# Graph attention layers, then multi-head causal attention over product-key memory rows

A Trainium2 kernel in raw Bass, and a series of changes to it. Each change is traced through the code, then its result is given.

After two graph-attention layers the kernel runs eight heads over sixteen 128-row tiles. The first and last head are unrolled and the six between run in a `Fori` loop on the vector, scalar and tensor engines. For each tile the tensor and scalar engines form queries and key scores in PSUM bank 0, the vector engine selects 16 memory rows, the Pool queue gathers them into a four-slot `ring`, and the vector engine sums them with softmax weights into `kv`. The tensor engine then transposes keys, forms causal scores in banks 4 to 7, multiplies probabilities with values and projects through bank 1, and the vector engine adds the result to `xs`. Counting semaphores, most of them decremented after a wait, order the engines, and `dve_done` orders dependent vector instructions among themselves.

## The inputs

The reference program's inputs, by name, type and shape:

~~~text
x: float32 [2048, 128]
adj: int32 [2048, 2048]
L0_gnn_W_gcn: float32 [127, 127]
L0_gnn_W_att: float32 [128, 128]
L0_gnn_a_att: float32 [256, 1]
L0_ffn_weight: float32 [128, 128]
L0_ffn_bias: float32 [128]
L1_gnn_W: float32 [128, 128]
L1_gnn_a: float32 [256, 1]
L1_ffn_Wq_pk: float32 [128, 1024]
L1_ffn_pk_keys: float32 [2, 128, 8, 64]
L1_ffn_Wq: float32 [128, 1024]
L1_ffn_keys_table: float32 [131072, 128]
L1_ffn_values_table: float32 [131072, 128]
L1_ffn_Wo: float32 [1024, 128]
~~~

## The kernel

This version passes the check below. Parts that the changes do not touch are left out, as marked.

~~~python
from contextlib import ExitStack
import concourse.bass as bass
from concourse import mybir
F32 = mybir.dt.float32
BF16 = mybir.dt.bfloat16
I32 = mybir.dt.int32
U32 = mybir.dt.uint32
ALU = mybir.AluOpType
ACT = mybir.ActivationFunctionType
X = mybir.AxisListType.X
P = 128
N = 2048
T = N // P
D = 128
G = 4
GT = T // G
GC = N // G
HEADS = 8
NKEY = 128
TOPK = 16
DK = D // 2
NKV = NKEY * NKEY
QSCALE = float(D) ** -0.5
LN_EPS = 1e-5
MASK_FILL = -9e15
CAUSAL_FILL = -1e30
LOWEST = -3.0e38
ARC_MIN = 1.0 + 1e-7
MIN_NORM = 1e-15
LNS_EPS = 1e-8
ALPHA = 0.2
RING = 4
STAIRS = [(0, 1, 16), (1, 1, 8), (2, 2, 5), (4, 4, 3), (8, 8, 1)]
NCAND = sum(n * w for _, n, w in STAIRS)
class Count:
    def __init__(self):
        self.n = 0
    def one(self):
        self.n += 1
        return 1
def build(nc, x_d, adj_d, wg_d, watt_d, aatt_d, wffn_d, bffn_d, wgat_d, agat_d, wpkq_d, pkk_d, table_d, wo_d, out_d):
    with ExitStack() as ctx:
        def sb(name, shape, dt=F32):
            return ctx.enter_context(nc.sbuf_tensor(name, shape, dt))
        def sem(name):
            return ctx.enter_context(nc.semaphore(name))
        ps = ctx.enter_context(nc.psum_tensor("ps", [P, 8, 512], F32))
# ... lines 48 to 61 left out
        maskb = ring[:, :, :, :].rearrange("p r k c -> p (r k c)").bitcast(BF16).rearrange("p (t n) -> p t n", t=T)
        kv = work[:, 0:2 * N].rearrange("p (t c) -> p t c", t=T)
        kT = work[:, 2 * N:3 * N]
        prob = work[:, 3 * N:5 * N].rearrange("p (s n) -> p s n", s=2)
        ident = sb("ident", [P, P])
        causal = sb("causal", [P, P])
        ones = sb("ones", [P, P])
# ... lines 69 to 78 left out
        stats = sb("stats", [P, T, 6])
        mv = sb("mv", [P, T, 2])
        sc = sb("sc", [P, 24, T])
        s1 = sb("s1", [P, T])
        mrow = sb("mrow", [P, T])
        mq = sb("mq", [P, T])
        nb = sb("nb", [P, T])
        mm = sb("mm", [P, T])
        rsum = sb("rsum", [P, T])
        rinv = sb("rinv", [P, T])
        wpkq = sb("wpkq", [P, 2 * D])
        keyd = sb("keyd", [P, 2 * NKEY])
        wo = sb("wo", [P, D])
        qpk = sb("qpk", [P, P])
        qT = sb("qT", [P, 8, P])
        sim = sb("sim", [P, 2, 2 * NKEY])
        simr = sb("simr", [P, 2, NKEY])
        pos = sb("pos", [P, 2, TOPK], U32)
        half = sb("half", [P, 2, 2, TOPK])
        cand = sb("cand", [P, 2, NCAND])
        candr = sb("candr", [P, NCAND])
        best = sb("best", [P, 2, TOPK])
        bpos = sb("bpos", [P, TOPK], U32)
        bposf = sb("bposf", [P, TOPK])
        pick = sb("pick", [P, TOPK, NCAND])
        rowf = sb("rowf", [P, TOPK])
        rows = sb("rows", [P, RING, TOPK], U32)
        nbest = sb("nbest", [P, 2])
        wexp = sb("wexp", [P, 2, TOPK])
        wsum = sb("wsum", [P, 2])
        wrec = sb("wrec", [P, 2])
        wgt = sb("wgt", [P, 4, TOPK])
        hoff = sb("hoff", [P, 1])
        acc = sb("acc", [P, 2, 2, 2 * D])
        nmax = sb("nmax", [P, 2])
        psum_row = sb("psum_row", [P, 4])
        prec = sb("prec", [P, 4])
        oT = sb("oT", [P, P])
        in_x, in_w, in_wg, in_adj = sem("in_x"), sem("in_w"), sem("in_wg"), [sem(f"in_adj{i}") for i in range(3)]
        const_pool = sem("const_pool")
        wg_zero, const_ok, sign_ok = sem("wg_zero"), sem("const_ok"), sem("sign_ok")
        staged_free, dve_done, act_done = sem("staged_free"), sem("dve_done"), sem("act_done")
        to_act, from_act = sem("to_act"), sem("from_act")
        rows_ready, tr_full, tr_sb = sem("rows_ready"), sem("tr_full"), sem("tr_sb")
        mm_full, mm_read, prep_sb = sem("mm_full"), sem("mm_read"), sem("prep_sb")
        abs_ready, sgn_ready, sgn_full, sgn_sb = sem("abs_ready"), sem("sgn_ready"), sem("sgn_full"), sem("sgn_sb")
        t_ready, v_ready, lr_ready = sem("t_ready"), sem("v_ready"), sem("lr_ready")
        p_ready, p_used, pt_full, pt_sb = sem("p_ready"), sem("p_used"), sem("pt_full"), sem("pt_sb")
# ... lines 127 to 130 left out
        head_in, head_used, wo_in, wo_used = sem("head_in"), sem("head_used"), sem("wo_in"), sem("wo_used")
        qp_full, qp_sb, sim_full, sim_sb, bank0_free = sem("qp_full"), sem("qp_sb"), sem("sim_full"), sem("sim_sb"), sem("bank0_free")
        best_ready, wexp_ready, rows_full = sem("best_ready"), sem("wexp_ready"), sem("rows_full")
        gathered, slot_free = [sem(f"gathered{i}") for i in range(RING)], sem("slot_free")
        kv_full, kt_full, kt_sb = sem("kv_full"), sem("kt_full"), sem("kt_sb")
        s_full, nmax_full, prob_full = sem("s_full"), sem("nmax_full"), sem("prob_full")
        ot_full, ot_sb, proj_full, bank1_free = sem("ot_full"), sem("ot_sb"), sem("proj_full"), sem("bank1_free")
        out_ready, out_done = sem("out_ready"), sem("out_done")
# ... lines 139 to 146 left out
            def load_head(h):
                sp.dma_start(wpkq[:, :], wpkq_d[h]).then_inc(head_in, 16)
                sp.dma_start(keyd[0:DK, 0:NKEY], pkk_d[h, 0:DK, :]).then_inc(head_in, 16)
                sp.dma_start(keyd[DK:2 * DK, NKEY:2 * NKEY], pkk_d[h, DK:2 * DK, :]).then_inc(head_in, 16)
# ... lines 151 to 167 left out
        def _(pool):
            nc.gpsimd.memset(wg[:, :], 0.0).then_inc(wg_zero, 1)
            nc.gpsimd.memset(keyd[:, :], 0.0).then_inc(const_pool, 1)
            nc.gpsimd.memset(ident[:, :], 0.0).then_inc(const_pool, 1)
            nc.gpsimd.memset(causal[:, :], 0.0).then_inc(const_pool, 1)
            nc.gpsimd.memset(hoff[:, :], 0.0).then_inc(const_pool, 1)
            pool.wait_ge(const_pool, 4)
            nc.gpsimd.affine_select(out=ident[:, :], in_=ident[:, :], compare_op=ALU.not_equal, fill=1.0,
                                    base=0, pattern=[[-1, P]], channel_multiplier=1).then_inc(const_pool, 1)
            nc.gpsimd.affine_select(out=causal[:, :], in_=causal[:, :], compare_op=ALU.is_ge, fill=CAUSAL_FILL,
                                    base=0, pattern=[[-1, P]], channel_multiplier=1).then_inc(const_pool, 1)
            nc.gpsimd.iota(iota[:, :], pattern=[[1, NCAND]], base=0, channel_multiplier=0,
                           allow_small_or_imprecise_dtypes=True).then_inc(const_pool, 1)
            pool.wait_ge(const_pool, 7)
            nc.gpsimd.memset(ones[:, :], 1.0).then_inc(const_ok, 1)
            def gather(t):
                pool.wait_ge(rows_full, 1)
                pool.sem_inc(rows_full, -1)
                pool.wait_ge(slot_free, 1)
                pool.sem_inc(slot_free, -1)
                for k in range(TOPK):
                    nc.gpsimd.indirect_dma_start(
                        ring[:, t % RING, k, :], None, table_d,
                        bass.IndirectOffsetOnAxis(ap=rows[:, t % RING, k:k + 1], axis=0),
                    ).then_inc(gathered[t % RING], 16)
# ... lines 193 to 196 left out
        def _(dve):
            v = nc.vector
            c = Count()
            S = [sc[:, i, :] for i in range(24)]
            def bc(a, w):
                return a.unsqueeze(2).to_broadcast([P, T, w])
            def ask():
                dve.wait_ge(from_act, 1)
                dve.sem_inc(from_act, -1)
# ... lines 206 to 229 left out
            def square_sum(out, a, buf):
                v.tensor_tensor(buf[:, :, 1:D], a[:, :, 1:D], a[:, :, 1:D], ALU.mult).then_inc(dve_done, c.one())
                dve.wait_ge(dve_done, c.n)
                v.tensor_reduce(out, buf[:, :, 1:D], X, ALU.add).then_inc(dve_done, c.one())
                dve.wait_ge(dve_done, c.n)
# ... lines 235 to 331 left out
            def collect(t):
                dve.wait_ge(hp_full, 1)
                dve.sem_inc(hp_full, -1)
                v.reciprocal(rinv[:, t:t + 1], rsum[:, t:t + 1]).then_inc(dve_done, c.one())
                dve.wait_ge(dve_done, c.n)
                v.tensor_scalar(u[:, t, :], ps[:, t % 2, 0:D], rinv[:, t:t + 1], None, ALU.mult).then_inc(dve_done, c.one())
                dve.wait_ge(dve_done, c.n)
                dve.sem_inc(hp_free, 1)
            def attend(layer):
                for t in range(T):
                    masked(layer, t)
                    if t >= 3:
                        collect(t - 3)
                for t in range(T - 3, T):
                    collect(t)
                dve.wait_ge(p_used, 3)
                dve.sem_inc(p_used, -3)
            def elu():
                v.tensor_scalar(xnf, uf, 0.0, None, ALU.min).then_inc(to_act, 1)
                ask()
                v.scalar_tensor_tensor(hBf, xnf, -1.0, uf, ALU.add, ALU.max).then_inc(dve_done, c.one())
                dve.wait_ge(dve_done, c.n)
# ... lines 354 to 431 left out
            def find_start(t):
                s = t % 2
                dve.wait_ge(sim_sb, 1)
                dve.sem_inc(sim_sb, -1)
                dve.sem_inc(bank0_free, 1)
                for p in range(2):
                    v.max(half[:, p, 0, 0:8], sim[:, s, p * NKEY:(p + 1) * NKEY]).then_inc(dve_done, c.one())
            def find_replace(t):
                s = t % 2
                for p in range(2):
                    one = sim[:, s, p * NKEY:(p + 1) * NKEY]
                    v.match_replace(simr[:, p, :], half[:, p, 0, 0:8], one, LOWEST).then_inc(dve_done, c.one())
                for p in range(2):
                    one = sim[:, s, p * NKEY:(p + 1) * NKEY]
                    v.max_index(pos[:, p, 0:8], half[:, p, 0, 0:8], one).then_inc(dve_done, c.one())
            def find_second(t):
                for p in range(2):
                    v.max(half[:, p, 0, 8:16], simr[:, p, :]).then_inc(dve_done, c.one())
            def find_index(t):
                for p in range(2):
                    v.max_index(pos[:, p, 8:16], half[:, p, 0, 8:16], simr[:, p, :]).then_inc(dve_done, c.one())
            def find_rows(t):
                v.tensor_copy(half[:, 0, 1, :], pos[:, 0, :]).then_inc(dve_done, c.one())
                v.tensor_scalar(half[:, 1, 1, :], pos[:, 1, :], float(NKEY), hoff[:, 0:1], ALU.mult, ALU.add).then_inc(dve_done, c.one())
            def find_pairs(t):
                at = 0
                for i0, n, w in STAIRS:
                    out = cand[:, :, at:at + n * w].rearrange("p c (i j) -> p c i j", i=n)
                    first = half[:, 0, :, i0:i0 + n].unsqueeze(3).to_broadcast([P, 2, n, w])
                    second = half[:, 1, :, 0:w].unsqueeze(2).to_broadcast([P, 2, n, w])
                    v.tensor_tensor(out, first, second, ALU.add).then_inc(dve_done, c.one())
                    at += n * w
            def find_best(t):
                v.max(best[:, t % 2, 0:8], cand[:, 0, :]).then_inc(dve_done, c.one())
            def find_best_replace(t):
                v.match_replace(candr[:, :], best[:, t % 2, 0:8], cand[:, 0, :], LOWEST).then_inc(dve_done, c.one())
                v.max_index(bpos[:, 0:8], best[:, t % 2, 0:8], cand[:, 0, :]).then_inc(dve_done, c.one())
                v.tensor_scalar(nbest[:, t % 2:t % 2 + 1], best[:, t % 2, 0:1], -1.0, None, ALU.mult).then_inc(dve_done, c.one())
            def find_best_second(t):
                v.max(best[:, t % 2, 8:16], candr[:, :]).then_inc(best_ready, 1)
            def find_best_index(t):
                v.max_index(bpos[:, 8:16], best[:, t % 2, 8:16], candr[:, :]).then_inc(dve_done, c.one())
            def look_up_1(t):
                v.tensor_copy(bposf[:, :], bpos[:, :]).then_inc(dve_done, c.one())
            def look_up_2(t):
                v.tensor_tensor(pick[:, :, :], bposf[:, :].unsqueeze(2).to_broadcast([P, TOPK, NCAND]),
                                     iota[:, :].unsqueeze(1).to_broadcast([P, TOPK, NCAND]), ALU.is_equal).then_inc(dve_done, c.one())
            def look_up_3(t):
                v.tensor_tensor(pick[:, :, :], pick[:, :, :],
                                     cand[:, 1, :].unsqueeze(1).to_broadcast([P, TOPK, NCAND]), ALU.mult).then_inc(dve_done, c.one())
            def look_up_4(t):
                v.tensor_reduce(rowf[:, :], pick[:, :, :], X, ALU.add).then_inc(dve_done, c.one())
            def look_up_5(t):
                v.tensor_copy(rows[:, t % RING, :], rowf[:, :]).then_inc(rows_full, 1)
            def weigh(t):
                dve.wait_ge(wexp_ready, 1)
                dve.sem_inc(wexp_ready, -1)
                v.reciprocal(wrec[:, t % 2:t % 2 + 1], wsum[:, t % 2:t % 2 + 1]).then_inc(dve_done, c.one())
                dve.wait_ge(dve_done, c.n)
                v.tensor_scalar(wgt[:, t % 4, :], wexp[:, t % 2, :], wrec[:, t % 2:t % 2 + 1], None, ALU.mult).then_inc(dve_done, c.one())
            def find_all(t):
                for f in (find_start, find_replace, find_second, find_index, find_rows, find_pairs, find_best,
                          find_best_replace):
                    f(t)
                    dve.wait_ge(dve_done, c.n)
                find_best_second(t)
                v.tensor_copy(bposf[:, 0:8], bpos[:, 0:8]).then_inc(dve_done, c.one())
                dve.wait_ge(dve_done, c.n)
                find_best_index(t)
                dve.wait_ge(dve_done, c.n)
                for f in (look_up_1, look_up_2, look_up_3, look_up_4):
                    f(t)
                    dve.wait_ge(dve_done, c.n)
                look_up_5(t)
            def sum_rows(t, k):
                row, w = ring[:, t % RING, k, :], wgt[:, t % 4, k:k + 1]
                a = acc[:, t % 2, k % 2, :]
                if k < 2:
                    v.tensor_scalar(a, row, w, None, ALU.mult).then_inc(dve_done, c.one())
                else:
                    v.scalar_tensor_tensor(a, row, w, a, ALU.mult, ALU.add).then_inc(dve_done, c.one())
                return c.n
            def score_max(t):
                dve.wait_ge(s_full, 1)
                dve.sem_inc(s_full, -1)
                v.reduce_max(nmax[:, t % 2:t % 2 + 1],
                             ps[:, 4:8, :].rearrange("p b n -> p (b n)")[:, 0:(t + 1) * P], X,
                             negate=True).then_inc(nmax_full, 1)
            def add_out(t):
                dve.wait_ge(proj_full, 1)
                dve.sem_inc(proj_full, -1)
                v.reciprocal(prec[:, t % 4:t % 4 + 1], psum_row[:, t % 4:t % 4 + 1]).then_inc(dve_done, c.one())
                dve.wait_ge(dve_done, c.n)
                if t == T - 1:
                    dve.sem_inc(wo_used, 1)
                v.scalar_tensor_tensor(xs[:, t, :], ps[:, 1, P:2 * P], prec[:, t % 4:t % 4 + 1], xs[:, t, :],
                                       ALU.mult, ALU.add).then_inc(bank1_free, 1)
            def add_sums(t):
                v.tensor_tensor(kv[:, t, :], acc[:, t % 2, 0, :], acc[:, t % 2, 1, :], ALU.add).then_inc(kv_full, 1)
            def step(h, t, first, last):
                a = (t + 2) % T
                find = not (last and t >= T - 2)
                prev = not (first and t == 0)
                if t == T - 2 and find:
                    v.tensor_scalar(hoff[:, :], hoff[:, :], float(NKV), None, ALU.add).then_inc(dve_done, c.one())
                if find:
                    find_start(a)
                dve.wait_ge(dve_done, c.n)
                if find:
                    find_replace(a)
                dve.wait_ge(gathered[t % RING], h * (16 * TOPK * (T // RING)) + 16 * TOPK * (t // RING + 1))
                sum_rows(t, 0)
                n1 = sum_rows(t, 1)
                if not (first and t < 2):
                    add_out((t - 2) % T)
                if t == 1:
                    add_sums(0)
                dve.wait_ge(dve_done, n1 - 2)
                if find:
                    find_second(a)
                dve.wait_ge(dve_done, n1 - 1)
                n2 = sum_rows(t, 2)
                dve.wait_ge(dve_done, n1)
                n3 = sum_rows(t, 3)
                if prev and (t - 1) % T < 8:
                    score_max((t - 1) % T)
                if find:
                    dve.wait_ge(dve_done, n2 - 1)
                    find_index(a)
                dve.wait_ge(dve_done, n2)
                n4 = sum_rows(t, 4)
                dve.wait_ge(dve_done, n3)
                n5 = sum_rows(t, 5)
                if prev and (t - 1) % T >= 8:
                    score_max((t - 1) % T)
                if find:
                    dve.wait_ge(dve_done, n4 - 1)
                    find_rows(a)
                dve.wait_ge(dve_done, n4)
                n6 = sum_rows(t, 6)
                dve.wait_ge(dve_done, n5)
                n7 = sum_rows(t, 7)
                if not (last and t >= T - 1):
                    weigh((t + 1) % T)
                if find:
                    dve.wait_ge(dve_done, n6 - 1)
                    find_pairs(a)
                dve.wait_ge(dve_done, n6)
                n8 = sum_rows(t, 8)
                dve.wait_ge(dve_done, n7)
                n9 = sum_rows(t, 9)
                if find:
                    dve.wait_ge(dve_done, n8 - 1)
                    find_best(a)
                dve.wait_ge(dve_done, n8)
                n10 = sum_rows(t, 10)
                if find:
                    dve.wait_ge(dve_done, n10 - 1)
                    find_best_replace(a)
                dve.wait_ge(dve_done, n9)
                n11 = sum_rows(t, 11)
                if find:
                    dve.wait_ge(dve_done, n11 - 1)
                    find_best_second(a)
                dve.wait_ge(dve_done, n10)
                n12 = sum_rows(t, 12)
                if find:
                    dve.wait_ge(dve_done, n12)
                    find_best_index(a)
                dve.wait_ge(dve_done, n11)
                n13 = sum_rows(t, 13)
                if find:
                    dve.wait_ge(dve_done, n13 - 1)
                    look_up_1(a)
                dve.wait_ge(dve_done, n12)
                n14 = sum_rows(t, 14)
                if find:
                    dve.wait_ge(dve_done, n14 - 1)
                    look_up_2(a)
                dve.wait_ge(dve_done, n13)
                n15 = sum_rows(t, 15)
                if find:
                    dve.wait_ge(dve_done, n15 - 1)
                    look_up_3(a)
                    dve.wait_ge(dve_done, c.n)
                    look_up_4(a)
                    dve.wait_ge(dve_done, c.n)
                    look_up_5(a)
                dve.wait_ge(dve_done, c.n)
                dve.sem_inc(slot_free, 1)
                if t > 0:
                    add_sums(t)
                if last and t == T - 1:
                    dve.sem_inc(out_ready, 1)
            dve.sem_inc(slot_free, RING)
            dve.sem_inc(bank0_free, 1)
            dve.sem_inc(bank1_free, 1)
            find_all(0)
            weigh(0)
            find_all(1)
            dve.wait_ge(dve_done, c.n)
            dve.sem_inc(dve_done, -c.n)
            c.n = 0
            for t in range(T):
                step(0, t, True, False)
            dve.wait_ge(dve_done, c.n)
            dve.sem_inc(dve_done, -c.n)
            c.n = 0
            with dve.Fori(1, HEADS - 1) as h:
                for t in range(T):
                    step(h, t, False, False)
                dve.wait_ge(dve_done, c.n)
                dve.sem_inc(dve_done, -c.n)
                c.n = 0
            for t in range(T):
                step(HEADS - 1, t, False, True)
            add_out(T - 2)
            score_max(T - 1)
            dve.wait_ge(proj_full, 1)
            dve.sem_inc(proj_full, -1)
            v.reciprocal(prec[:, 3:4], psum_row[:, 3:4]).then_inc(dve_done, c.one())
            dve.wait_ge(dve_done, c.n)
            v.scalar_tensor_tensor(xs[:, T - 1, :], ps[:, 1, P:2 * P], prec[:, 3:4], xs[:, T - 1, :],
                                   ALU.mult, ALU.add).then_inc(out_ready, 1)
        @block.scalar
        def _(act):
            s = nc.scalar
            S = [sc[:, i, :] for i in range(24)]
            act.wait_ge(wg_zero, 1)
            act.dma_start(wg[1:D, 1:D], wg_d).then_inc(in_wg, 16)
            act.dma_start(watt[:, :], watt_d).then_inc(in_w, 16)
# ... lines 663 to 667 left out
            act.dma_start(bffn[64:P, :], bffn_d.partition_broadcast(64)).then_inc(in_w, 16)
            def answer(out, in_, func, scale=1.0):
                act.wait_ge(to_act, 1)
                act.sem_inc(to_act, -1)
                s.activation(out, in_, func, scale=scale).then_inc(from_act, 1)
            def turned(reader):
                for g in range(G):
                    act.wait_ge(tr_full, 1)
                    act.sem_inc(tr_full, -1)
                    s.activation(aT[:, g * GC:(g + 1) * GC], ps[:, g, :], ACT.Copy).then_inc(reader, 1)
            answer(S[1], S[0], ACT.Sqrt)
            answer(sc[:, 7:9, :], sc[:, 3:5, :], ACT.Sqrt)
# ... lines 680 to 684 left out
            s.activation(S[6], S[5], ACT.Exp)
            s.activation(S[7], S[5], ACT.Exp, scale=-1.0).then_inc(from_act, 1)
            answer(S[15], S[14], ACT.Sqrt)
            answer(S[20], S[19], ACT.Sqrt)
# ... lines 689 to 692 left out
            def prepare():
                for g in range(G):
                    act.wait_ge(hT_full, 1)
                    act.sem_inc(hT_full, -1)
                    s.activation(hT[:, g * GC:(g + 1) * GC], ps[:, g, :], ACT.Copy).then_inc(hT_sb, 1)
            def attend(layer):
                def turned_probs():
                    act.wait_ge(pt_full, 1)
                    act.sem_inc(pt_full, -1)
                    s.activation(pts[:, self_parity[0] % 2, :], ps[:, 2 + self_parity[0] % 2, :],
                                 ACT.Copy).then_inc(pt_sb, 1)
                    self_parity[0] += 1
                self_parity = [0]
                def probs(t):
                    row = prow[:, t % 3, :]
                    act.wait_ge(t_ready, 1)
                    act.sem_inc(t_ready, -1)
                    if layer == 1:
                        s.activation(row, row, ACT.Identity, bias=s1[:, t:t + 1]).then_inc(v_ready, 1)
                        act.wait_ge(lr_ready, 1)
                        act.sem_inc(lr_ready, -1)
                    s.activation(row, row, ACT.Exp, bias=nb[:, t:t + 1],
                                 accum_out=rsum[:, t:t + 1]).then_inc(p_ready, 1)
                probs(0)
                for t in range(T):
                    for b in range(T // 4):
                        if b == 2 and t + 1 < T:
                            probs(t + 1)
                        turned_probs()
# ... lines 722 to 726 left out
            answer(S[14], S[13], ACT.Ln)
            answer(xn[:, :, 1:D], xn[:, :, 1:D], ACT.Tanh, scale=0.5)
            answer(S[4], S[3], ACT.Sqrt)
            act.wait_ge(to_act, 1)
            act.sem_inc(to_act, -1)
            s.activation(S[6], S[5], ACT.Exp)
            s.activation(S[7], S[5], ACT.Exp, scale=-1.0).then_inc(from_act, 1)
            answer(S[15], S[14], ACT.Sqrt)
            answer(S[1], S[0], ACT.Sqrt)
# ... lines 736 to 741 left out
                act.wait_ge(sgn_full, 1)
                act.sem_inc(sgn_full, -1)
                s.activation(uf[:, g * GC:(g + 1) * GC], ps[:, 4 + g, :], ACT.Sign).then_inc(sgn_sb, 1)
            answer(S[1], S[0], ACT.Sqrt)
            turned(tr_sb)
            prepare()
            attend(1)
            answer(xnf, xnf, ACT.Exp)
            answer(S[1], S[0], ACT.Sqrt)
            turned(tr_sb)
            def project_out(t):
                act.wait_ge(qp_full, 1)
                act.sem_inc(qp_full, -1)
                s.activation(qpk[:, :], ps[:, 0, 0:P], ACT.Copy)
                s.activation(qT[:, t % 8, :], ps[:, 0, P:2 * P], ACT.Copy, scale=QSCALE).then_inc(qp_sb, 1)
                act.wait_ge(sim_full, 1)
                act.sem_inc(sim_full, -1)
                if t == T - 1:
                    act.sem_inc(head_used, 1)
                s.activation(sim[:, t % 2, :], ps[:, 0, 2 * P:4 * P], ACT.Copy).then_inc(sim_sb, 1)
            def exp_best(t):
                act.wait_ge(best_ready, 1)
                act.sem_inc(best_ready, -1)
                s.activation(wexp[:, t % 2, :], best[:, t % 2, :], ACT.Exp, bias=nbest[:, t % 2:t % 2 + 1],
                             accum_out=wsum[:, t % 2:t % 2 + 1]).then_inc(wexp_ready, 1)
            def softmax(t):
                act.wait_ge(nmax_full, 1)
                act.sem_inc(nmax_full, -1)
                L = (t + 1) * P
                s.activation(prob[:, t % 2, 0:L], ps[:, 4:8, :].rearrange("p b n -> p (b n)")[:, 0:L], ACT.Exp,
                             bias=nmax[:, t % 2:t % 2 + 1], accum_out=psum_row[:, t % 4:t % 4 + 1]).then_inc(prob_full, 1)
            def turned_out(t, parity):
                for b in range(t // 4 + 1):
                    n = min(4, t + 1 - 4 * b)
                    act.wait_ge(pt_full, 1)
                    act.sem_inc(pt_full, -1)
                    s.activation(pts[:, (parity + b) % 2, 0:n * P], ps[:, 2 + (parity + b) % 2, 0:n * P],
                                 ACT.Copy).then_inc(pt_sb, 1)
                act.wait_ge(ot_full, 1)
                act.sem_inc(ot_full, -1)
                s.activation(oT[:, :], ps[:, 1, 0:P], ACT.Copy).then_inc(ot_sb, 1)
            def key_out(t):
                act.wait_ge(kt_full, 1)
                act.sem_inc(kt_full, -1)
                s.activation(kT[:, t * P:(t + 1) * P], ps[:, 2, 0:P], ACT.Copy).then_inc(kt_sb, 1)
            def step(t, first, last):
                if not (last and t >= T - 1):
                    exp_best((t + 1) % T)
                if not (last and t >= T - 3):
                    project_out((t + 3) % T)
                if t == 1:
                    key_out(0)
                if not (first and t == 0):
                    softmax((t - 1) % T)
                    turned_out((t - 1) % T, PARITY[(t - 1) % T])
                if t > 0:
                    key_out(t)
            project_out(0)
            project_out(1)
            exp_best(0)
            project_out(2)
            for t in range(T):
                step(t, True, False)
            with act.Fori(1, HEADS - 1):
                for t in range(T):
                    step(t, False, False)
            for t in range(T):
                step(t, False, True)
            softmax(T - 1)
            turned_out(T - 1, PARITY[T - 1])
        @block.tensor
        def _(pe):
            m = nc.tensor
            def turn(rows_sem):
                pe.wait_ge(rows_sem, 1)
                pe.sem_inc(rows_sem, -1)
                for g in range(G):
                    for i in range(GT):
                        ins = m.transpose(ps[:, g, i * P:(i + 1) * P], xn[:, g * GT + i, :], ident[:, :])
                    ins.then_inc(tr_full, 1)
            pe.wait_ge(const_ok, 1)
            turn(rows_ready)
            pe.wait_ge(in_wg, 16)
            for g in range(G):
                pe.wait_ge(tr_sb, 1)
                pe.sem_inc(tr_sb, -1)
                for i in range(GT):
                    t = g * GT + i
                    ins = m.matmul(ps[:, 4 + g, i * P:(i + 1) * P], aT[:, t * P:(t + 1) * P], wg[:, :],
                                   start=True, stop=True)
                ins.then_inc(mm_full, 1)
            turn(rows_ready)
            def prepare(w, layer):
                for g in range(G):
                    pe.wait_ge(tr_sb, 1)
                    pe.sem_inc(tr_sb, -1)
                    m.matmul(ps[:, g, :], w[:, :], aT[:, g * GC:(g + 1) * GC], start=True, stop=True).then_inc(hT_full, 1)
                for g in range(G):
                    for i in range(GT):
                        t = g * GT + i
                        ins = m.matmul(ps[:, 4 + g, i * P:(i + 1) * P], aT[:, t * P:(t + 1) * P], w[:, :],
                                       start=True, stop=True)
                    ins.then_inc(h_full, 1)
                pe.wait_ge(h_sb, 1)
# ... lines 846 to 848 left out
                for t in range(T):
                    ins = m.matmul(ps[:, 4, t:t + 1], hT[:, t * P:(t + 1) * P], avec[:, layer, 0:1], start=True, stop=True)
                ins.then_inc(s_full1, 1)
                for g in range(G):
                    m.matmul(ps[:, g, :], a2b[:, layer, :], hT[:, g * GC:(g + 1) * GC], start=True, stop=True).then_inc(s2_full, 1)
                pe.wait_ge(h_sb, G - 1)
                pe.sem_inc(h_sb, -(G - 1))
                pe.wait_ge(s2_sb, 1)
                pe.sem_inc(s2_sb, -1)
            def attend():
                blocks = [(t, b) for t in range(T) for b in range(T // 4)]
                def turn_probs(n):
                    t, b = blocks[n]
                    if b == 0:
                        pe.wait_ge(p_ready, 1)
                        pe.sem_inc(p_ready, -1)
                    for i in range(4):
                        j = 4 * b + i
                        ins = m.transpose(ps[:, 2 + n % 2, i * P:(i + 1) * P], prow[:, t % 3, j * P:(j + 1) * P], ident[:, :])
                    ins.then_inc(pt_full, 1)
                def sum_probs(n):
                    t, b = blocks[n]
                    if b == 0 and t >= 2:
                        pe.wait_ge(hp_free, 1)
                        pe.sem_inc(hp_free, -1)
                    pe.wait_ge(pt_sb, 1)
                    pe.sem_inc(pt_sb, -1)
                    for i in range(4):
                        j = 4 * b + i
                        ins = m.matmul(ps[:, t % 2, 0:D], pts[:, n % 2, i * P:(i + 1) * P], hB[:, j, :],
                                       start=(j == 0), stop=(j == T - 1))
                        if b == T // 4 - 1 and i == 0:
                            ins.then_inc(p_used, 1)
                    if b == T // 4 - 1:
# ... lines 883 to 897 left out
            for g in range(G):
                pe.wait_ge(sgn_ready, 1)
                pe.sem_inc(sgn_ready, -1)
                for i in range(GT):
                    t = g * GT + i
                    m.matmul(ps[:, g, i * P:(i + 1) * P], hT[:, t * P:(t + 1) * P], wabs[:, :], start=True, stop=True)
                for i in range(GT):
                    t = g * GT + i
                    ins = m.matmul(ps[:, 4 + g, i * P:(i + 1) * P], sgT[:, t * P:(t + 1) * P], wsgn[:, :],
                                   start=True, stop=True)
                ins.then_inc(sgn_full, 1)
            turn(rows_ready)
            prepare(wgat, 1)
            attend()
            turn(rows_ready)
            pe.wait_ge(tr_sb, G)
            pe.sem_inc(tr_sb, -G)
            def project(t):
                if t == 0:
                    pe.wait_ge(head_in, 48)
                    pe.sem_inc(head_in, -48)
                pe.wait_ge(bank0_free, 1)
                pe.sem_inc(bank0_free, -1)
                cols = aT[:, t * P:(t + 1) * P]
                m.matmul(ps[:, 0, 0:P], wpkq[:, 0:D], cols, start=True, stop=True)
                m.matmul(ps[:, 0, P:2 * P], wpkq[:, D:2 * D], cols, start=True, stop=True).then_inc(qp_full, 1)
                pe.wait_ge(qp_sb, 1)
                pe.sem_inc(qp_sb, -1)
                m.matmul(ps[:, 0, 2 * P:4 * P], qpk[:, :], keyd[:, :], start=True, stop=True).then_inc(sim_full, 1)
            def turn_keys(t):
                pe.wait_ge(kv_full, 1)
                pe.sem_inc(kv_full, -1)
                m.transpose(ps[:, 2, 0:P], kv[:, t, 0:D], ident[:, :]).then_inc(kt_full, 1)
            def scores(t):
                pe.wait_ge(kt_sb, 1)
                pe.sem_inc(kt_sb, -1)
                for at in range(0, t * P, 512):
                    w = min(512, t * P - at)
                    m.matmul(ps[:, 4 + at // 512, 0:w], qT[:, t % 8, :], kT[:, at:at + w], start=True, stop=True)
                own = ps[:, 4 + t // 4, t * P % 512:t * P % 512 + P]
                m.matmul(own, ident[:, :], causal[:, :], start=True, stop=False)
                m.matmul(own, qT[:, t % 8, :], kT[:, t * P:(t + 1) * P], start=False, stop=True).then_inc(s_full, 1)
            def values(t, parity):
                pe.wait_ge(prob_full, 1)
                pe.sem_inc(prob_full, -1)
                last = t // 4
                def turn_probs(b):
                    for j in range(4 * b, min(4 * b + 4, t + 1)):
                        ins = m.transpose(ps[:, 2 + (parity + b) % 2, j % 4 * P:(j % 4 + 1) * P],
                                          prob[:, t % 2, j * P:(j + 1) * P], ident[:, :])
                    ins.then_inc(pt_full, 1)
                turn_probs(0)
                pe.wait_ge(bank1_free, 1)
                pe.sem_inc(bank1_free, -1)
                for b in range(last + 1):
                    if b < last:
                        turn_probs(b + 1)
                    pe.wait_ge(pt_sb, 1)
                    pe.sem_inc(pt_sb, -1)
                    for j in range(4 * b, min(4 * b + 4, t + 1)):
                        ins = m.matmul(ps[:, 1, 0:P], kv[:, j, D:2 * D], pts[:, (parity + b) % 2, j % 4 * P:(j % 4 + 1) * P],
                                       start=(j == 0), stop=(j == t))
                ins.then_inc(ot_full, 1)
                if t == 0:
                    pe.wait_ge(wo_in, 16)
                    pe.sem_inc(wo_in, -16)
                pe.wait_ge(ot_sb, 1)
                pe.sem_inc(ot_sb, -1)
                m.matmul(ps[:, 1, P:2 * P], oT[:, :], wo[:, :], start=True, stop=True).then_inc(proj_full, 1)
            def step(t, first, last):
                if not (last and t >= T - 3):
                    project((t + 3) % T)
                if t == 1:
                    turn_keys(0)
                    scores(0)
                if not (first and t == 0):
                    values((t - 1) % T, PARITY[(t - 1) % T])
                if t > 0:
                    turn_keys(t)
                    scores(t)
            project(0)
            project(1)
            project(2)
            for t in range(T):
                step(t, True, False)
            with pe.Fori(1, HEADS - 1):
                for t in range(T):
                    step(t, False, False)
            for t in range(T):
                step(t, False, True)
            values(T - 1, PARITY[T - 1])
PARITY = [sum(s // 4 + 1 for s in range(t)) % 2 for t in range(T)]
def kernel(x, adj, L0_gnn_W_gcn, L0_gnn_W_att, L0_gnn_a_att, L0_ffn_weight, L0_ffn_bias, L1_gnn_W, L1_gnn_a,
           L1_ffn_Wq_pk, L1_ffn_pk_keys, L1_ffn_Wq, L1_ffn_keys_table, L1_ffn_values_table, L1_ffn_Wo):
    import numpy as np
    import concourse.bacc as bacc
    from concourse.bass_utils import run_bass_kernel_spmd
# ... lines 995 to 1011 left out
    arrays = {n: np.ascontiguousarray(a) for n, a in arrays.items()}
    nc = bacc.Bacc("TRN2", target_bir_lowering=False, num_devices=1)
    args = [nc.dram_tensor(n, a.shape, mybir.dt.from_np(a.dtype), kind="ExternalInput").ap() for n, a in arrays.items()]
    args.append(nc.dram_tensor("out", (N, D), F32, kind="ExternalOutput").ap())
# ... lines 1016 to 1019 left out
~~~

## The check

Each version is built for the chip and then run in the instruction-level simulator with its race detector on. The run must end, and the outputs must be finite and agree with the reference within bounds. A version can fail by a data race (a PSUM bank conflict among them), a semaphore race, a deadlock, NaN or inf, wrong values, a read of memory that it has not written, or a refusal by the build. The simulator fills memory that was never written with NaN and refuses most reads of bytes that still belong to an earlier tile.

## Change 1, to the kernel above

This one passes the check and is taken as given; a later change starts from it.

~~~diff
--- before.py
+++ after.py
@@ -90,7 +90,7 @@
         keyd = sb("keyd", [P, 2 * NKEY])
         wo = sb("wo", [P, D])
         qpk = sb("qpk", [P, P])
-        qT = sb("qT", [P, 8, P])
+        qT = sb("qT", [P, 4, P])
         sim = sb("sim", [P, 2, 2 * NKEY])
         simr = sb("simr", [P, 2, NKEY])
         pos = sb("pos", [P, 2, TOPK], U32)
@@ -753,7 +753,7 @@
                 act.wait_ge(qp_full, 1)
                 act.sem_inc(qp_full, -1)
                 s.activation(qpk[:, :], ps[:, 0, 0:P], ACT.Copy)
-                s.activation(qT[:, t % 8, :], ps[:, 0, P:2 * P], ACT.Copy, scale=QSCALE).then_inc(qp_sb, 1)
+                s.activation(qT[:, t % 4, :], ps[:, 0, P:2 * P], ACT.Copy, scale=QSCALE).then_inc(qp_sb, 1)
                 act.wait_ge(sim_full, 1)
                 act.sem_inc(sim_full, -1)
                 if t == T - 1:
@@ -787,13 +787,13 @@
             def step(t, first, last):
                 if not (last and t >= T - 1):
                     exp_best((t + 1) % T)
-                if not (last and t >= T - 3):
-                    project_out((t + 3) % T)
                 if t == 1:
                     key_out(0)
                 if not (first and t == 0):
                     softmax((t - 1) % T)
                     turned_out((t - 1) % T, PARITY[(t - 1) % T])
+                if not (last and t >= T - 3):
+                    project_out((t + 3) % T)
                 if t > 0:
                     key_out(t)
             project_out(0)
@@ -933,10 +933,10 @@
                 pe.sem_inc(kt_sb, -1)
                 for at in range(0, t * P, 512):
                     w = min(512, t * P - at)
-                    m.matmul(ps[:, 4 + at // 512, 0:w], qT[:, t % 8, :], kT[:, at:at + w], start=True, stop=True)
+                    m.matmul(ps[:, 4 + at // 512, 0:w], qT[:, t % 4, :], kT[:, at:at + w], start=True, stop=True)
                 own = ps[:, 4 + t // 4, t * P % 512:t * P % 512 + P]
                 m.matmul(own, ident[:, :], causal[:, :], start=True, stop=False)
-                m.matmul(own, qT[:, t % 8, :], kT[:, t * P:(t + 1) * P], start=False, stop=True).then_inc(s_full, 1)
+                m.matmul(own, qT[:, t % 4, :], kT[:, t * P:(t + 1) * P], start=False, stop=True).then_inc(s_full, 1)
             def values(t, parity):
                 pe.wait_ge(prob_full, 1)
                 pe.sem_inc(prob_full, -1)
@@ -965,13 +965,13 @@
                 pe.sem_inc(ot_sb, -1)
                 m.matmul(ps[:, 1, P:2 * P], oT[:, :], wo[:, :], start=True, stop=True).then_inc(proj_full, 1)
             def step(t, first, last):
-                if not (last and t >= T - 3):
-                    project((t + 3) % T)
                 if t == 1:
                     turn_keys(0)
                     scores(0)
                 if not (first and t == 0):
                     values((t - 1) % T, PARITY[(t - 1) % T])
+                if not (last and t >= T - 3):
+                    project((t + 3) % T)
                 if t > 0:
                     turn_keys(t)
                     scores(t)
~~~

## Change 2, on top of change 1

~~~diff
--- before.py
+++ after.py
@@ -109,7 +109,7 @@
         wrec = sb("wrec", [P, 2])
         wgt = sb("wgt", [P, 4, TOPK])
         hoff = sb("hoff", [P, 1])
-        acc = sb("acc", [P, 2, 2, 2 * D])
+        acc = sb("acc", [P, 2, 2 * D])
         nmax = sb("nmax", [P, 2])
         psum_row = sb("psum_row", [P, 4])
         prec = sb("prec", [P, 4])
@@ -489,6 +489,7 @@
                 v.reciprocal(wrec[:, t % 2:t % 2 + 1], wsum[:, t % 2:t % 2 + 1]).then_inc(dve_done, c.one())
                 dve.wait_ge(dve_done, c.n)
                 v.tensor_scalar(wgt[:, t % 4, :], wexp[:, t % 2, :], wrec[:, t % 2:t % 2 + 1], None, ALU.mult).then_inc(dve_done, c.one())
+                dve.wait_ge(dve_done, c.n)
             def find_all(t):
                 for f in (find_start, find_replace, find_second, find_index, find_rows, find_pairs, find_best,
                           find_best_replace):
@@ -505,7 +506,7 @@
                 look_up_5(t)
             def sum_rows(t, k):
                 row, w = ring[:, t % RING, k, :], wgt[:, t % 4, k:k + 1]
-                a = acc[:, t % 2, k % 2, :]
+                a = acc[:, k % 2, :]
                 if k < 2:
                     v.tensor_scalar(a, row, w, None, ALU.mult).then_inc(dve_done, c.one())
                 else:
@@ -526,26 +527,24 @@
                     dve.sem_inc(wo_used, 1)
                 v.scalar_tensor_tensor(xs[:, t, :], ps[:, 1, P:2 * P], prec[:, t % 4:t % 4 + 1], xs[:, t, :],
                                        ALU.mult, ALU.add).then_inc(bank1_free, 1)
-            def add_sums(t):
-                v.tensor_tensor(kv[:, t, :], acc[:, t % 2, 0, :], acc[:, t % 2, 1, :], ALU.add).then_inc(kv_full, 1)
             def step(h, t, first, last):
                 a = (t + 2) % T
                 find = not (last and t >= T - 2)
                 prev = not (first and t == 0)
+                if not (last and t >= T - 1):
+                    weigh((t + 1) % T)
                 if t == T - 2 and find:
                     v.tensor_scalar(hoff[:, :], hoff[:, :], float(NKV), None, ALU.add).then_inc(dve_done, c.one())
                 if find:
                     find_start(a)
+                if prev and t != 1:
+                    add_out((t - 2) % T)
                 dve.wait_ge(dve_done, c.n)
                 if find:
                     find_replace(a)
                 dve.wait_ge(gathered[t % RING], h * (16 * TOPK * (T // RING)) + 16 * TOPK * (t // RING + 1))
                 sum_rows(t, 0)
                 n1 = sum_rows(t, 1)
-                if not (first and t < 2):
-                    add_out((t - 2) % T)
-                if t == 1:
-                    add_sums(0)
                 dve.wait_ge(dve_done, n1 - 2)
                 if find:
                     find_second(a)
@@ -571,8 +570,6 @@
                 n6 = sum_rows(t, 6)
                 dve.wait_ge(dve_done, n5)
                 n7 = sum_rows(t, 7)
-                if not (last and t >= T - 1):
-                    weigh((t + 1) % T)
                 if find:
                     dve.wait_ge(dve_done, n6 - 1)
                     find_pairs(a)
@@ -619,8 +616,9 @@
                     look_up_5(a)
                 dve.wait_ge(dve_done, c.n)
                 dve.sem_inc(slot_free, 1)
-                if t > 0:
-                    add_sums(t)
+                if prev and t == 0:
+                    add_out(T - 1)
+                v.tensor_tensor(kv[:, t, :], acc[:, 0, :], acc[:, 1, :], ALU.add).then_inc(kv_full, 1)
                 if last and t == T - 1:
                     dve.sem_inc(out_ready, 1)
             dve.sem_inc(slot_free, RING)
@@ -785,21 +783,19 @@
                 act.sem_inc(kt_full, -1)
                 s.activation(kT[:, t * P:(t + 1) * P], ps[:, 2, 0:P], ACT.Copy).then_inc(kt_sb, 1)
             def step(t, first, last):
-                if not (last and t >= T - 1):
-                    exp_best((t + 1) % T)
-                if t == 1:
-                    key_out(0)
                 if not (first and t == 0):
                     softmax((t - 1) % T)
                     turned_out((t - 1) % T, PARITY[(t - 1) % T])
                 if not (last and t >= T - 3):
                     project_out((t + 3) % T)
-                if t > 0:
-                    key_out(t)
+                if not (last and t >= T - 2):
+                    exp_best((t + 2) % T)
+                key_out(t)
             project_out(0)
             project_out(1)
             exp_best(0)
             project_out(2)
+            exp_best(1)
             for t in range(T):
                 step(t, True, False)
             with act.Fori(1, HEADS - 1):
@@ -965,16 +961,12 @@
                 pe.sem_inc(ot_sb, -1)
                 m.matmul(ps[:, 1, P:2 * P], oT[:, :], wo[:, :], start=True, stop=True).then_inc(proj_full, 1)
             def step(t, first, last):
-                if t == 1:
-                    turn_keys(0)
-                    scores(0)
                 if not (first and t == 0):
                     values((t - 1) % T, PARITY[(t - 1) % T])
                 if not (last and t >= T - 3):
                     project((t + 3) % T)
-                if t > 0:
-                    turn_keys(t)
-                    scores(t)
+                turn_keys(t)
+                scores(t)
             project(0)
             project(1)
             project(2)
~~~

The change gives acc one buffer per parity of k, sums every tile into kv at its step's end, and reorders weigh, add_out, exp_best and the key work. Two things are to be checked: whether the kv addition has read acc before the next tile's sum_rows writes it, and whether values(T - 1) has finished reading kv before the next head's sum overwrites kv[:, 0, :].

The addition into `kv[:, t, :]` ends vector step t, after `dve.wait_ge(dve_done, c.n)` has covered all sixteen sums. Step t + 1 begins with `weigh`, whose reciprocal and multiply are each waited for through `dve_done`. In the last head's step 15, which skips `weigh`, `add_out(13)` waits for its own reciprocal. The Trainium skill's page "PSUM — Partial Sum Buffer" states that the vector queue is a strict FIFO: the addition stands in front of these instructions, and `sum_rows` stands behind their waits. So `acc` has been read before it is rewritten.

`values(15)` runs in tensor step 0 of the next head. It reads `kv[:, j, D:2 * D]` for all sixteen j, then issues the projection matmul that increments `proj_full`. Vector step 0 takes two such increments: `add_out(14)` after `find_start`, and `add_out(T - 1)` directly before the new sum. The second belongs to `values(15)`. It can arrive, since `score_max(15)` follows `sum_rows(t, 5)` in that step and `add_out(14)` gives `bank1_free`. Only then is `kv[:, 0, :]` overwritten.

Verdict: it passes the check.

Result: the version passed the check.

## Change 3, on top of change 2

~~~diff
--- before.py
+++ after.py
@@ -616,8 +616,8 @@
                     look_up_5(a)
                 dve.wait_ge(dve_done, c.n)
                 dve.sem_inc(slot_free, 1)
-                if prev and t == 0:
-                    add_out(T - 1)
+                if prev:
+                    add_out((t - 1) % T)
                 v.tensor_tensor(kv[:, t, :], acc[:, 0, :], acc[:, 1, :], ALU.add).then_inc(kv_full, 1)
                 if last and t == T - 1:
                     dve.sem_inc(out_ready, 1)
~~~

The change makes the add_out near the end of step run for tile t - 1 whenever prev holds, where it ran only at t == 0, and leaves the earlier add_out call as it was. Two things are to be checked: whether each wait on proj_full has a matching increment that can arrive before it, and whether each tile's projection is added to xs exactly once per head.

In the first head `prev` is false in step 0, and `if prev and t != 1:` skips step 1. The first `add_out` is thus the one at the end of step 1, for tile 0. It takes the `proj_full` of `values(0)`, which tensor step 1 reaches because `score_max(0)` ran earlier in vector step 1. The count is 0 again. In step 2 the early line calls `add_out((t - 2) % T)`, tile 0 once more, and waits for another increment.

That increment belongs to `values(1)`, which starts by waiting on `prob_full`. `softmax(1)` would give it, but waits on `nmax_full`. The next to raise that is `score_max(1)`, and it stands behind `sum_rows(t, 3)` in vector step 2, after the blocked wait. Vector waits for tensor, tensor for scalar, scalar for vector.

At the second place, a head of the loop makes 15 early and 16 late calls against 16 `proj_full` increments, so most tiles are due to be added to `xs` twice. Each wait precedes its addition, so the circle is met first.

Verdict: it deadlocks.

Result: the version deadlocked.

~~~text
DeadlockException: Deadlock detected!
simulate(): machine quiescent with 5 timeline(s) still parked — deadlock:
  Core 0: ACT waits for DVE, DVE waits for PE, PE waits for ACT.
  The program has branches, so an instruction said to be still to come may never run.
  Core 0: ACT is stuck at I-7587 (EventSemaphore, just before kernel.py:769): nmax_full (Sem164) is 0 and must be >= 1. DVE I-2401 (TensorReduce, kernel.py:518) would add 1, but comes 14 instructions after I-2380, where DVE is stuck; 46 more instructions would add to it.
  Core 0: DVE is stuck at I-2380 (EventSemaphore, just before kernel.py:524): proj_full (Sem168) is 0 and must be >= 1. PE I-10563 (Matmult, kernel.py:962) would add 1, but comes 8 instructions after I-10552, where PE is stuck; 46 more instructions would add to it.
[cut]
~~~

## Change 4, on top of change 2

~~~diff
--- before.py
+++ after.py
@@ -537,8 +537,8 @@
                     v.tensor_scalar(hoff[:, :], hoff[:, :], float(NKV), None, ALU.add).then_inc(dve_done, c.one())
                 if find:
                     find_start(a)
-                if prev and t != 1:
-                    add_out((t - 2) % T)
+                if prev:
+                    score_max((t - 1) % T)
                 dve.wait_ge(dve_done, c.n)
                 if find:
                     find_replace(a)
~~~

The change replaces the add_out call after find_start with score_max((t - 1) % T) under prev, and leaves the later score_max and add_out calls of step as they were. Two things are to be checked: whether each score_max has its own s_full increment that can arrive before its wait, and whether every tile's values gets a bank1_free and has its projection added to xs.

In the first head `prev` becomes true in step 1. There the new line calls `score_max(0)`, which takes the `s_full` of `scores(0)` from tensor step 0; the count is 0 again. After `sum_rows(t, 3)` the kept line `if prev and (t - 1) % T < 8:` calls `score_max(0)` a second time and waits for another `s_full`.

The first call lets `softmax(0)` run, and `values(0)` uses the seeded `bank1_free`. `project(4)` has the `bank0_free` of `find_start(3)`, so the tensor engine comes to `turn_keys(1)`. It waits on `kv_full`, whose tile 0 increment `turn_keys(0)` has used. The next comes from the `kv` addition at the end of vector step 1, behind the second `score_max(0)`. `scores(1)`, the next source of `s_full`, stands behind `turn_keys(1)`. Vector and tensor wait for each other.

The second place is broken too. The first head now has no `add_out`, so `values(1)` would find `bank1_free` at 0, and tiles 0 to 13 never reach `xs`. That wait lies in tensor step 2, behind `turn_keys(1)`, so the `s_full` circle is met first.

Verdict: it deadlocks.

Result: the version deadlocked.

~~~text
DeadlockException: Deadlock detected!
simulate(): machine quiescent with 5 timeline(s) still parked — deadlock:
  Core 0: DVE waits for PE, PE waits for DVE.
  The program has branches, so an instruction said to be still to come may never run.
  Core 0: DVE is stuck at I-2305 (EventSemaphore, just before kernel.py:518): s_full (Sem163) is 0 and must be >= 1. PE I-10246 (Matmult, kernel.py:935) would add 1, but comes 5 instructions after I-10240, where PE is stuck; 46 more instructions would add to it.
  Core 0: PE is stuck at I-10240 (EventSemaphore, just before kernel.py:926): kv_full (Sem160) is 0 and must be >= 1. DVE I-2365 (TensorTensor, kernel.py:621) would add 1, but comes 35 instructions after I-2305, where DVE is stuck; 46 more instructions would add to it.
[cut]
~~~
